# A change to a kernel

A Trainium2 kernel in raw Bass for eight cores. Each change is traced through the code before it is run; then its result is given, and at the end why.

## The inputs

From the reference program:

~~~python
kernel_name = 'mk_audio_tower_d1_tok_aud1d768_r4_ddd79c'
~~~

The reference program's inputs, by name, type and shape, before any split over the cores:

~~~text
x: float32 [8, 120000]
L0_tok_conv_w0: float32 [128, 1, 10]
L0_tok_ln_g0: float32 [128]
L0_tok_ln_b0: float32 [128]
L0_tok_conv_w1: float32 [128, 128, 3]
L0_tok_ln_g1: float32 [128]
L0_tok_ln_b1: float32 [128]
L0_tok_conv_w2: float32 [128, 128, 3]
L0_tok_ln_g2: float32 [128]
L0_tok_ln_b2: float32 [128]
L0_tok_conv_w3: float32 [128, 128, 3]
L0_tok_ln_g3: float32 [128]
L0_tok_ln_b3: float32 [128]
L0_tok_conv_w4: float32 [128, 128, 3]
L0_tok_ln_g4: float32 [128]
L0_tok_ln_b4: float32 [128]
L0_tok_conv_w5: float32 [128, 128, 2]
L0_tok_ln_g5: float32 [128]
L0_tok_ln_b5: float32 [128]
L0_tok_conv_w6: float32 [128, 128, 2]
L0_tok_ln_g6: float32 [128]
L0_tok_ln_b6: float32 [128]
L0_tok_fln_g: float32 [128]
L0_tok_fln_b: float32 [128]
L0_tok_proj_w: float32 [128, 192]
L0_tok_proj_b: float32 [192]
L0_attn_w_qkv: float32 [576, 192]
L0_attn_w_proj: float32 [192, 192]
L0_attn_b_proj: float32 [192]
L0_ffn_gate_weight: float32 [8, 192]
L0_ffn_gate_bias: float32 [8]
L0_ffn_w1: float32 [8, 128, 192]
L0_ffn_w2: float32 [8, 192, 128]
L0_ffn_w3: float32 [8, 128, 192]
L0_ffn_sw1: float32 [128, 192]
L0_ffn_sw2: float32 [192, 128]
L0_ffn_sw3: float32 [128, 192]
~~~

## The kernel

This version passes the check below. Parts that the changes do not touch are left out, as marked.

~~~python
import math
from contextlib import ExitStack
import numpy as np
import concourse.bass as bass
from concourse import mybir
f32 = mybir.dt.float32
f16 = mybir.dt.float16
bf16 = mybir.dt.bfloat16
i32 = mybir.dt.int32
ACT = mybir.ActivationFunctionType
ALU = mybir.AluOpType
AX = mybir.AxisListType
CH = 128
BATCH, POS_ALL = 8, 374
CORES = 8
POS = -(-POS_ALL // CORES)
POS_PAD = POS + 1
# ... lines 18 to 22 left out
STEPS = BATCH * POS_PAD * 64 // STEP0
# ... lines 24 to 27 left out
COLS = 512
XROWS = HALF * TAPS[0] * QUAD
SROWS = 3 * TAPS[0] * QUAD
X_LEN = STEP0 * (STEPS + 2) + 8
FRONT_SIZES = {"mask": XROWS, "chunk_sum": 8, "w0": CH, "w0_rows": QUAD * CH, "take_high": 1}
FRONT_COLS = sum(FRONT_SIZES.values())
FRONT_ENDS = np.cumsum(list(FRONT_SIZES.values())).tolist()
FRONT = {name: slice(end - size, end) for (name, size), end in zip(FRONT_SIZES.items(), FRONT_ENDS)}
# ... lines 36 to 40 left out
LAST = {G0: STEPS, G1: STEPS, G2: STEPS, G3: STEPS + 3}
UNITS = [("L0", 6), ("L0", 7), (G2, 0), (G2, 1), ("L0", 0), ("L0", 1), (G0, 0), ("L0", 2), (G0, 1), ("L0", 3),
         (G1, 0), ("L0", 4), (G1, 1), ("L0", 5), (G3, 0), (G3, 1)]
BEHIND = [1] * 4 + [0] * 12
UNIT = {kind: u for u, kind in enumerate(UNITS)}
BANK = [0, 1, 2, 0, 1, 2, 0, 1, 2, 0, 1, 2, 0, 1, 2, 1]
STAGE = [u % 4 for u in range(16)]
VECTOR_CASTS = [[], [UNIT[G2, 1]], [], [], [UNIT[G3, 0]]]
VECTOR_HIGH = [u for place in VECTOR_CASTS for u in place]
TILES = {G0: [(1, t) for t in range(8)], G1: [(1, t) for t in range(8, 16)],
# ... lines 51 to 57 stand in the diff
GRAM_OPS, GRAM_FROM = 7, 3
GRAM_LAST = STEPS - 2
GROUP_ROOT_AT = 480
G1_LINKS = 2 + GRAM_OPS
EARLY_OPS = 2
TAIL_STEPS = {3: (2, STEPS + 1), 4: (3, STEPS + 2), 5: (4, STEPS + 3)}
HALO_UNIT = [("L0", 7), (G1, 1), (G2, 1), (G3, 0), (G3, 1)]
def first_step(kind):
    return 0 if kind == "L0" else FIRST[kind]
def last_step(kind):
    return STEPS - 1 if kind == "L0" else LAST[kind]
# ... lines 69 to 79 left out
def half_order(s):
    return (1, 0) if s > STEPS else (0, 1)
# ... lines 82 to 85 left out
def step_count(g, s):
    return sum(x <= s for x, _ in halves(g))
# ... lines 88 to 90 left out
def halo_count(layer, n):
    return sum(halo_made(layer, x) for x in range(n + 1))
# ... lines 93 to 108 left out
def conv_tower(nc, d, keep):
    lasting, gain_s, WH, WL, H5, M, bias, ones, wt, loads, splits = keep
    ident, gains = lasting[:, 0:128], lasting[:, 128:144]
    ctx = ExitStack()
    with ctx:
        def sb(name, shape, dt=f32):
            return ctx.enter_context(nc.sbuf_tensor(name, shape, dt))
# ... lines 116 to 120 left out
        mask = front[0:XROWS, FRONT["mask"]]
# ... lines 122 to 140 left out
        S = sb("windows_stacked", [SROWS, HALF, COLS], f16)
# ... lines 142 to 153 left out
        A = [sb(f"gelu{k}", [128, COLS]) for k in range(4)]
# ... lines 155 to 235 left out
        def high_half(eng, u, n):
            s = n - BEHIND[u]
            eng.wait_ge(gelu_done, in_order(u, s))
# ... lines 239 to 241 left out
            if at >= FIRST[reader]:
                half = {G2: 0, G3: 1}.get(kind)
                eng.wait_ge(y_ready[reader], step_count(reader, at) if half is None else half_count(reader, at, half))
            for layer, last in enumerate(HALO_UNIT):
                if (kind, part) == last and halo_made(layer, s):
                    eng.wait_ge(halo[layer], halo_count(layer, s))
# ... lines 248 to 261 left out
        def wait_low(eng, u, s):
            n = in_order(u, s)
            if n > POOL_UNITS:
                eng.wait_ge(tail_low, n - POOL_UNITS)
            else:
                eng.wait_ge(low_done, n)
        def keep_halo(eng, layer, n, reader, count):
            if not halo_made(layer, n):
                return
            eng.wait_ge(y_ready[reader], count)
            wait_low(eng, UNIT[HALO_UNIT[layer]], n - 1)
# ... lines 273 to 275 left out
        def low_half(eng, u, n):
            s = n - BEHIND[u]
            eng.wait_ge(high_done[vector_high(u, s)], high_count(u, s))
            ops, done = (nc.vector, tail_low) if n > STEPS else (nc.gpsimd, low_done)
# ... lines 280 to 282 left out
            ins.then_inc(done, 1)
        @block.sync
        def _(sp):
# ... lines 286 to 322 left out
            for n in range(STEPS + 1):
                step(n)
                for dst, src, done in later[n * share:(n + 1) * share]:
                    sp.dma_start(dst, src).then_inc(done, 16)
# ... lines 327 to 331 left out
        def _(pe):
# ... lines 333 to 480 left out
            def turn_projection():
                pe.wait_ge(proj_c, 2)
                pe.wait_ge(xhl_done, GRAM_LAST + 2)
                pe.wait_ge(scaled[G2], step_count(G2, STEPS))
# ... lines 485 to 487 left out
                nc.tensor.transpose(join_turns[0:D2, 257:258], pbc[:, 128:D], ident[0:1, 0:1]).then_inc(proj_t, 1)
            def with_qkv(dst, w1, w2, cols):
                nc.tensor.matmul(dst, w1[:], wt["qkv1"][:, cols], start=True, stop=False)
                nc.tensor.matmul(dst, w2[:], wt["qkv2"][:, cols], start=False, stop=True).then_inc(qkv_made, 1)
# ... lines 492 to 531 left out
        def _(dve):
            done = [0]
            def chained(ins):
                done[0] += 1
                ins.then_inc(setup, 1)
                dve.wait_ge(setup, done[0])
# ... lines 538 to 549 left out
            nc.vector.tensor_tensor(gram[:], GB[0:XROWS, 0:XROWS], mask, ALU.mult).then_inc(w0_expanded, 1)
# ... lines 551 to 567 left out
            def gram_scale(g):
# ... lines 569 to 579 left out
                nc.vector.tensor_tensor(XHL[:, 1, :], scaled_windows, XHL[:, 0, :], ALU.subtract).then_inc(xhl_done, 1)
            every_square = stats[:].rearrange("p a (t x) -> p (a t) x", x=3)[:, :, 2]
            norm_links = {g: [0] for g in range(4)}
            def statistics(g, s, places, links, count):
                y = Y[YPAIR[g]]
                for p in sorted({n // 2 for n in places}):
                    if 2 * p + 1 in places:
                        pair = y[:, 2 * p:2 * p + 2, :].rearrange("p t c -> p c t")
                    else:
                        pair = y[:, 2 * p, :].unsqueeze(2).to_broadcast([128, CH, 2])
                    made = nc.vector.bn_stats(stats[:, p, :], pair)
                count[0] += 1
                made.then_inc(links, 1)
                dve.wait_ge(links, count[0])
            def scale(g, s, b):
# ... lines 595 to 627 left out
            def norm_half_ops(g, s, b, links, made):
                dve.wait_ge(y_ready[g], half_count(g, s, b))
                statistics(g, s, half_tiles(g, s, b), links, made)
                for op in rsqrt_ops(group_root[g], every_square[:, 4 * b:4 * b + 4], 4, 4 * b):
# ... lines 632 to 634 left out
                    dve.wait_ge(links, made[0])
# ... lines 636 to 653 left out
            nc.vector.tensor_tensor(WL[:, first, :], W[:, first, :], WH[:, first, :], ALU.subtract).then_inc(first_weights, 1)
# ... lines 655 to 679 left out
            def centre_projection():
# ... lines 681 to 688 left out
                out_bias, low = slice(3 * D, 5 * D), slice(32, BROWS)
                chained(nc.vector.tensor_copy(bias[:, out_bias], wt["out_bias"][:]))
                yield
                nc.vector.tensor_tensor(bias[low, out_bias], wt["out_bias"][low, :], bias[low, out_bias], ALU.subtract)
# ... lines 693 to 737 left out
        def _(act):
# ... lines 739 to 741 left out
            nc.scalar.activation(row_high[:], w0_rows, ACT.Copy).then_inc(row_link, 1)
            act.wait_ge(w_centred, 1)
            nc.scalar.activation(WH[:, TAPS[1]:, :], W[:, TAPS[1]:, :], ACT.Copy).then_inc(w_high, 1)
            act.wait_ge(lasting_in, 16)
            nc.scalar.activation(gain_s[:], gains[:, 0:8], ACT.Copy, scale=ROOT_CH).then_inc(gains_ready, 1)
            act.wait_ge(gains_ready, 1)
            act.wait_ge(act_zero, 2)
            def gelu(u, n):
# ... lines 750 to 754 left out
                for layer, _, c, cols in unit_target(u, s):
                    ins = nc.scalar.activation(A[STAGE[u]][:, c:c + cols], E[BANK[u]][:, c:c + cols], ACT.Gelu,
                                               scale=gain_s[:, layer:layer + 1], bias=gains[:, 8 + layer:9 + layer])
# ... lines 758 to 768 left out
            def split(n):
                act.wait_ge(raw_in, 16 * sum(len(srcs) for srcs, _, _ in splits))
                for k in SPLIT_STEPS.get(n, []):
                    nc.scalar.activation(splits[k][1][:], raw[k][:], ACT.Copy).then_inc(split_high, 1)
            def keep_projection():
                act.wait_ge(proj_t, 1)
                act.wait_ge(bias_cleared, 3)
                for dst, src in ((PT1[:], join_turns[:, 0:128]), (PT2[:], join_turns[0:D2, 128:256]),
                                 (PB1[:, 0:BROWS:32], join_turns[:, 256:257].to_broadcast([128, 2])),
                                 (PB2[:, 0:BROWS:32], join_turns[0:D2, 257:258].to_broadcast([D2, 2]))):
                    nc.scalar.activation(dst, src, ACT.Copy).then_inc(proj_k, 1)
            for n in range(STEPS + 1, STEPS + 4):
# ... lines 781 to 788 left out
                if n == STEPS + 1:
# ... lines 790 to 792 left out
                    nc.scalar.activation(bias[:, 0:D], join_bias_q, ACT.Copy).then_inc(bias_rounded, 1)
                    act.wait_ge(qkv_made, 3)
                    nc.scalar.activation(bias[:, D:3 * D], join_bias_kv, ACT.Copy).then_inc(bias_rounded, 1)
# ... lines 796 to 798 left out
        def _(pool):
# ... lines 800 to 825 left out
            nc.gpsimd.tensor_tensor(WL[:, rest, :], W[:, rest, :], WH[:, rest, :], ALU.subtract).then_inc(weights_ready, 1)
# ... lines 827 to 839 left out
            for n in range(STEPS + 1):
                step(n)
            for n in sorted(SPLIT_STEPS):
                for k in SPLIT_STEPS[n]:
# ... lines 844 to 846 left out
                    nc.gpsimd.tensor_tensor(lo[:], raw[k][0:p], hi[0:p], ALU.subtract)
D = 192
D2 = D - 128
GROUPS = 3
GPOS = POS_PAD // GROUPS
TOK = BATCH * GPOS
NTOK = GROUPS * TOK
BROWS = 33
HEADS, HD = 12, 16
SLOT = 32
CHUNK = 128 // SLOT
CHUNKS = HEADS // CHUNK
VSLOT = 4 * HD
VTILES = HEADS * VSLOT // 128
UNITS_VV = [(g, half, part) for g in range(GROUPS) for part in range(2) for half in range(2)]
VV_BANKS = [2, 3, 1]
TURN_BANKS = ((3, 1, 2), (0, 3, 1))
VT_VECTOR = ((0, 0), (0, 1), (1, 0), (1, 1))
VT_SCALAR = ((0, 2), (1, 2))
QS_AT, QD_AT, QX_AT = (2, 3), (3, 4), (4, 5)
QT_AT, QW_AT, QL_AT, MIX_AT, OVER_AT = 8, 9, 9, 11, 11
VV_FAR = 60000.0
FINAL_BANKS = (1, 2, 0)
KEPT = (4, 5)
MIX_BANKS = (6, 7, 0)
# ... lines 872 to 880 stand in the diff
EXPERT_ORDER = [EXPERTS] + list(range(EXPERTS))
# ... lines 882 to 889 stand in the diff
    ctx = ExitStack()
    with ctx:
        def sb(name, shape, dt=f32):
            return ctx.enter_context(nc.sbuf_tensor(name, shape, dt))
        B = [ctx.enter_context(nc.psum_tensor(f"bank{k}", [128, COLS], f32)) for k in range(8)]
        B16 = [b[:].bitcast(f16) for b in B]
        near_l = sb("same_position_left", [GPOS + 1, TOK], bf16)
        near_r = sb("same_position_right", [GPOS + 1, NTOK], bf16)
        TA = sb("normed_tokens", [TOK, GROUPS, 128])
        h6 = sb("h6", [128, NTOK])
        z = sb("z", [128, NTOK])
        h0 = sb("resid", [TOK, GROUPS, D])
        r2 = sb("attn_scale", [TOK, 4])
# ... lines 903 to 905 left out
        vhl = sb("values_high_low", [TOK, 2, GROUPS, HEADS, HD + 1], f16)
        vn = sb("values_normed", [TOK, GROUPS * HEADS, HD])
        VN = [sb(f"values_normed_halves{k}", [TOK, GROUPS, HEADS, VSLOT], f16) for k in range(2)]
        ident16 = sb("ident_f16", [128, 128], f16)
        Q = sb("queries", [GPOS, GROUPS, HEADS, SLOT])
        raw = sb("values_as_they_come", [TOK, GROUPS, D])
        v2 = sb("values_squared", [TOK, GROUPS, D])
        least = sb("least_squared_norm", [TOK, GROUPS])
        more, same = (sb(name, [TOK, GROUPS, EXPERTS, EXPERTS]) for name in ("ranks_above", "ranks_equal"))
        n2 = sb("value_norms", [TOK, GROUPS * HEADS])
        KT = [sb(f"keys_turned{c}", [128, NTOK]) for c in range(CHUNKS)]
        VT = [sb(f"values_turned{k}", [128, VTILES, NTOK], f16) for k in range(2)]
# ... lines 918 to 929 stand in the diff
        YS = sb("y_rest", [128, NTOK], f16)
        stats = sb("tstats", [TOK, 2, BN])
        rt = [sb(f"t_rsqrt{n}", [TOK, GROUPS * HEADS]) for n in range(3)]
        sc = sb("sc", [TOK, GROUPS, EXPERTS])
        biased = sb("biased", [TOK, GROUPS, EXPERTS])
        gs = sb("gs", [TOK, GROUPS, 4])
        gk = sb("gk", [TOK, GROUPS, 4])
        ek = sb("ek", [TOK, GROUPS, EXPERTS])
        em = sb("em", [TOK, GROUPS, EXPERTS])
        cw = sb("cw", [TOK, GROUPS, EXPERTS])
        wsum = sb("wsum", [TOK, GROUPS])
        sl = [sb(f"silu{k}", [128, NTOK]) for k in range(2)]
        U = [sb(f"hidden{k}", [128, NTOK]) for k in range(2)]
        UH = sb("hidden_high", [128, NFE, NTOK], f16)
# ... lines 944 to 954 stand in the diff
        def g_cols(g):
            return slice(g * TOK, (g + 1) * TOK)
        def query_weights_turned(g):
            return pair(P0_BANKS, g).rearrange("p (h q) -> p h q", h=HEADS)
        def turned_values(k, p):
            return B16[TURN_BANKS[k][p]][:, 0:2 * NTOK].rearrange("p (c t) -> p c t", c=2)
        def wait_hidden_low(eng, n):
            if n in VECTOR_UL:
                eng.wait_ge(S["hid_low_v"], VECTOR_UL.index(n) + 1)
            else:
                eng.wait_ge(S["hid_low"], n + 1)
        def pair(banks, g):
            return B[banks[g // 2]][:, g % 2 * D:g % 2 * D + D]
        @block.tensor
        def _(pe):
# ... lines 970 to 972 left out
            def turn(src, bank, width, sem_):
                for g in range(GROUPS):
                    last = nc.tensor.transpose(B[bank][0:width, g_cols(g)], src(g), ident[:])
                last.then_inc(sem_, 1)
            for g in range(GROUPS):
                k = 0
                for tap in range(TAPS[6]):
                    c = 257 + 2 * TOK * g + tap
                    for part, w in ((0, WH), (0, WL), (1, WH)):
                        last = nc.tensor.matmul(B[0][:, g_cols(g)], H5[:, part, c:c + 2 * TOK - 1:2], w[:, 14 + tap, :],
                                                start=(k == 0), stop=(k == 5))
                        k += 1
            last.then_inc(S["y6"], 1)
            keep_warm(FILL["layer 6 norm"])
            pe.wait_ge(S["t6"], 1)
            turn(lambda g: TA[:, g, :], 2, 128, S["e6"])
            keep_warm(FILL["layer 6 gelu"])
            pe.wait_ge(S["h6"], 1)
            for g in range(GROUPS):
                last = nc.tensor.transpose(B[3][:, g_cols(g)], h6[:, g_cols(g)], ident[:])
            last.then_inc(S["fl_in"], 1)
            keep_warm(FILL["last norm"])
            for g in range(GROUPS):
                pe.wait_ge(S["fl_t"], g + 1)
                nc.tensor.transpose(B[FINAL_BANKS[g]][:, 0:TOK], TA[:, g, :], ident[:]).then_inc(S["fl_e"], 1)
            for g in range(GROUPS):
# ... lines 999 to 1001 left out
                nc.tensor.matmul(o, ones[:], bias[:, 3 * D:4 * D], start=False, stop=True).then_inc(S["pj"], 1)
            for at, banks in ((D, (3, 2)), (0, (0, 1))):
                for g in range(GROUPS):
                    o = pair(banks, g)
                    nc.tensor.matmul(o, z[:, g_cols(g)], M[:, D + at:2 * D + at], start=True, stop=False)
                    nc.tensor.matmul(o, ones[:], bias[:, D + at:2 * D + at], start=False, stop=True).then_inc(S["qkv"], 1)
            for g in range(GROUPS):
                o = pair((6, 7), g)[0:GPOS, :]
                nc.tensor.matmul(o, z[:, g * TOK:g * TOK + GPOS], M[:, 0:D], start=True, stop=False)
                nc.tensor.matmul(o, ones[:, 0:GPOS], bias[:, 0:D], start=False, stop=True).then_inc(S["qkv"], 1)
# ... lines 1012 to 1015 left out
            pe.wait_ge(S["r2"], 1)
            again(0)
            again(1)
            pe.wait_ge(S["k_s"], GROUPS)
            pe.wait_ge(S["v_raw"], 2)
            for c in range(CHUNKS):
                turn(lambda g: K[:, g, CHUNK * c:CHUNK * (c + 1), :].rearrange("p h d -> p (h d)"), c, 128, S["kt"])
            pe.wait_ge(S["q_s"], GROUPS)
            for g in range(GROUPS):
                for c in range(CHUNKS):
                    n = g * CHUNKS + c
                    last = nc.tensor.transpose(B[7][:, n * GPOS:(n + 1) * GPOS],
                                               Q[:, g, CHUNK * c:CHUNK * (c + 1), :].rearrange("p h d -> p (h d)"),
                                               ident[0:GPOS, 0:GPOS])
            last.then_inc(S["qt"], 1)
            def query_scores(bank, chunks):
                rows = 64 * len(chunks)
                nc.tensor.matmul(B[bank][0:rows, 0:NTOK], near_l[:, 0:rows], near_r[:], start=True, stop=False)
                for c in chunks:
                    r = 64 * (c % 2)
                    for g in range(GROUPS):
                        last = nc.tensor.matmul(B[bank][r:r + 64, g_cols(g)],
                                                QB[:, g * CHUNKS + c, :, :].rearrange("p h q -> p (h q)"),
                                                KT[c][:, g_cols(g)], start=False, stop=(g == GROUPS - 1))
                last.then_inc(S["s0"], 1)
            again(2)
            pe.wait_ge(S["kt_s"], CHUNKS)
            for k in range(2):
                pe.wait_ge(S["mask"], k + 1)
                for made in ("vn", "vn_h") if k == 0 else ("vn_r",):
                    pe.wait_ge(S[made], 1)
                for p, bank in enumerate(TURN_BANKS[k]):
                    if k and p:
                        pe.wait_ge(S["vt_v"], p)
                    for c in range(2):
                        for g in range(GROUPS):
                            last = nc.tensor.transpose(B16[bank][:, c * NTOK + g * TOK:c * NTOK + (g + 1) * TOK],
                                                       VN[k][:, g, 4 * p + 2 * c:4 * p + 2 * c + 2, :].rearrange("p h d -> p (h d)"), ident16[:])
                    last.then_inc(S["vt"], 1)
            def vv_scores(n):
                g, half, third = UNITS_VV[n]
                bank = VV_BANKS[n % len(VV_BANKS)]
                rows = slice(VSLOT * half, VSLOT * (half + 1))
                if n < len(VV_BANKS):
# ... lines 1060 to 1066 stand in the diff
                                            start=True, stop=True)
                last.then_inc(S["vv"], 1)
            def query_weights_turn():
                pe.wait_ge(S["ex0"], 2)
                for g in range(GROUPS):
                    o = pair(P0_BANKS, g)
                    nc.tensor.transpose(o[:, 0:128], S0[:, 0, g_cols(g)], ident[:])
# ... lines 1074 to 1083 stand in the diff
                    nc.tensor.matmul(o, P[0][:, g, h, :], vhl[:, 0, g, h, :], start=True, stop=False)
                    nc.tensor.matmul(o, P[0][:, g, h, :], vhl[:, 1, g, h, :], start=False, stop=False)
                    last = nc.tensor.matmul(o, P[1][:, g, h, :], vhl[:, 0, g, h, :], start=False, stop=True)
                last.then_inc(S["av"], 1)
            for n in range(len(UNITS_VV)):
                vv_scores(n)
                for k, chunks in enumerate(((0, 1), (2,))):
                    if n == QS_AT[k]:
                        pe.wait_ge(S["qb"], CHUNK)
                        query_scores(6 + k, chunks)
                if n == QT_AT:
                    query_weights_turn()
                if n == MIX_AT:
                    mix(0)
# ... lines 1098 to 1110 stand in the diff
            mixed_turn(1)
            mixed_turn(GROUPS - 1)
            out_proj(0)
            out_proj(1)
            out_proj(GROUPS - 1)
            keep_warm(FILL["experts norm"])
            for g in range(GROUPS):
                pe.wait_ge(S["xn"], g + 1)
                for bank, width, cols in zip(NORMED_BANKS[g // 2], (128, D2), (slice(0, 128), slice(128, D))):
                    nc.tensor.transpose(B[bank][0:width, g_cols(g % 2)], xn[:, g, cols], ident).then_inc(S["yt"], 1)
            keep_warm(FILL["experts input"])
            pe.wait_ge(S["yl"], 4)
            for g in range(GROUPS):
                c = g_cols(g)
                o = B[6][:, g * EXPERTS:(g + 1) * EXPERTS]
                nc.tensor.matmul(o, YH[:, c], wt["gateah"][:], start=True, stop=False)
                nc.tensor.matmul(o, YH[:, c], wt["gateal"][:], start=False, stop=False)
                nc.tensor.matmul(o, YL[:, c], wt["gateah"][:], start=False, stop=False)
                nc.tensor.matmul(o, YS[:, c], wt["gatebh"][:], start=False, stop=False)
                last = nc.tensor.matmul(o, YS[0:D2, c], wt["gatebl"][:], start=False, stop=True)
            last.then_inc(S["gate"], 1)
            def hidden(n):
                e = EXPERT_ORDER[n]
                for bank, w, done, free in ((n % 2, "w1", "f1", "silu"), (2 + n % 2, "w3", "f3", "gated")):
                    if n >= 2:
                        pe.wait_ge(S[free], n - 1)
                    o = B[bank][:, 0:NTOK]
                    nc.tensor.matmul(o, wt[w + "ah"][:, e, :], YH[:], start=True, stop=False)
                    nc.tensor.matmul(o, wt[w + "ah"][:, e, :], YL[:], start=False, stop=False)
                    nc.tensor.matmul(o, wt[w + "al"][:, e, :], YH[:], start=False, stop=False)
                    nc.tensor.matmul(o, wt[w + "bh"][:, e, :], YS[:], start=False, stop=False)
                    nc.tensor.matmul(o, wt[w + "bl"][:, e, :], YS[0:D2, :], start=False, stop=True).then_inc(S[done], 1)
            def expert_out(n):
                e = EXPERT_ORDER[n]
                if n == 0:
                    pe.wait_ge(S["h0"], 2)
                elif n == 1:
                    pe.wait_ge(S["sig"], 1)
                elif n == NFE - 1:
                    pe.wait_ge(S["gated"], n)
                else:
                    pe.wait_ge(S["acc"], GROUPS * (n - 1))
                banks = out_banks(n)
                pe.wait_ge(S["hid_high"], n + 1)
# ... lines 1155 to 1159 left out
                for g in range(GROUPS):
                    nc.tensor.matmul(pair(banks, g), UL[:, n, g_cols(g)], wt["w2ah"][:, e, :],
                                     start=False, stop=(g != 0)).then_inc(S["fo"], 1)
# ... lines 1163 to 1170 left out
        def _(act):
            A = nc.scalar.activation
            act.wait_ge(S["e6"], 1)
            A(h6[:].rearrange("c (g b j) -> c b g j", g=GROUPS, b=BATCH),
              B[2][:, 0:NTOK].rearrange("c (b g j) -> c b g j", g=GROUPS, b=BATCH), ACT.Gelu, scale=gain_s[:, 6:7], bias=gains[:, 14:15]).then_inc(S["h6"], 1)
            for g in range(GROUPS):
                act.wait_ge(S["fl_e"], g + 1)
                A(z[:, g_cols(g)], B[FINAL_BANKS[g]][:, 0:TOK], ACT.Identity, scale=gain_s[:, 7:8], bias=gains[:, 15:16]).then_inc(S["z"], 1)
            act.wait_ge(S["tiny"], 1)
            A(tiny[:, 1:2], tiny[:, 0:1], ACT.Exp)
            for bank, some in ((3, slice(0, 2)), (2, slice(2, 3))):
                act.wait_ge(S["qkv"], some.stop)
                o = B[bank][:, 0:(some.stop - some.start) * D].rearrange("p (g c) -> p g c", c=D)
                A(v2[:, some, :], o, ACT.Square).then_inc(S["square"], 1)
                A(raw[:, some, :], o, ACT.Copy).then_inc(S["v_raw"], 1)
            act.wait_ge(S["r2"], 1)
            act.wait_ge(S["padded"], 3)
            for g in range(GROUPS):
                act.wait_ge(S["qkv"], GROUPS + max(g + 1, 2))
                A(K[:, g, :, 0:HD], pair((0, 1), g).rearrange("p (h d) -> p h d", h=HEADS), ACT.Copy,
                  scale=r2[:, g:g + 1]).then_inc(S["k_s"], 1)
            act.wait_ge(S["qkv"], 3 * GROUPS)
            for g in range(GROUPS):
                A(Q[:, g, :, 0:HD], pair((6, 7), g)[0:GPOS, :].rearrange("p (h d) -> p h d", h=HEADS), ACT.Copy,
                  scale=r2[0:GPOS, g:g + 1]).then_inc(S["q_s"], 1)
            act.wait_ge(S["kt"], 1)
            A(KT[0][:], B[0][:, 0:NTOK], ACT.Copy).then_inc(S["kt_s"], 1)
            act.wait_ge(S["vn_f"], 1)
            A(VN[0][:].rearrange("p g h d -> p (g h) d")[:, :, HD:2 * HD], vn[:], ACT.Copy).then_inc(S["vn_h"], 1)
            for c in range(1, CHUNKS):
                act.wait_ge(S["kt"], c + 1)
                A(KT[c][:], B[c][:, 0:NTOK], ACT.Copy).then_inc(S["kt_s"], 1)
            act.wait_ge(S["qt"], 1)
            for h in range(CHUNK):
                A(QB[:, :, h, :], B[7][:, 0:GROUPS * CHUNKS * GPOS].rearrange("p (n q) -> p n q", q=GPOS), ACT.Copy,
                  scale=wt["slots"][:, h:h + 1]).then_inc(S["qb"], 1)
            for k, p in VT_SCALAR:
                act.wait_ge(S["vt"], 3 * k + p + 1)
# ... lines 1209 to 1221 stand in the diff
                        A(S0[0:rows, k, :], S0[0:rows, k, :], ACT.Exp, scale=0.25).then_inc(S["ex0"], 1)
                if n == QW_AT:
                    for g in range(GROUPS):
                        act.wait_ge(S["p0t"], max(g + 1, 2))
                        A(P[0][:, g, :, 0:GPOS], query_weights_turned(g), ACT.Copy).then_inc(S["p0_high"], 1)
# ... lines 1227 to 1234 stand in the diff
                A(YH[:, cols], B[NORMED_BANKS[n][0]][:, wide], ACT.Copy).then_inc(S["yh"], 1)
                A(YS[0:D2, cols], B[NORMED_BANKS[n][1]][0:D2, wide], ACT.Copy).then_inc(S["yh"], 1)
            act.wait_ge(S["xn"], GROUPS)
            for n, some in enumerate((slice(0, 2), slice(2, 3))):
                A(h0[:, some, :], B[KEPT[n]][:, 0:(some.stop - some.start) * D].rearrange("p (g d) -> p g d", d=D), ACT.Copy).then_inc(S["h0"], 1)
            act.wait_ge(S["gate"], 1)
            A(sc[:], B[6][:, 0:GROUPS * EXPERTS].rearrange("p (g e) -> p g e", g=GROUPS), ACT.Sigmoid).then_inc(S["sig"], 1)
            for n in range(NFE):
                act.wait_ge(S["f1"], n + 1)
                if n >= 2:
                    act.wait_ge(S["gated"], n - 1)
                A(sl[n % 2][:], B[n % 2][:, 0:NTOK], ACT.Silu).then_inc(S["silu"], 1)
        @block.vector
        def _(dve):
# ... lines 1249 to 1254 left out
            def rsqrt(spare, source, n, low=None, eps=None, factor=1.0, dst=None, done=None):
# ... lines 1256 to 1269 left out
                chained(last) if done is None else last.then_inc(done, 1)
# ... lines 1271 to 1277 left out
            v.memset(tiny[:], 0.0).then_inc(S["tiny"], 1)
            dve.wait_ge(S["y6"], 1)
            token_stats(B[0][:, 0:256], B[0][:, 256:384], CH)
            r = rsqrt((0, NTOK), squares, 4, 0.0, EPS_SUM)
            v.tensor_tensor(TA[:], B[0][:, 0:NTOK].rearrange("p (g c) -> p g c", g=GROUPS),
                            r[:, 0:GROUPS].unsqueeze(2).to_broadcast([TOK, GROUPS, CH]), ALU.mult).then_inc(S["t6"], 1)
# ... lines 1284 to 1286 left out
            dve.wait_ge(S["fl_in"], 1)
            token_stats(B[3][:, 0:256], B[3][:, 256:384], CH)
            r = rsqrt((3, NTOK), squares, 4, 0.0, EPS_SUM)
            for g in range(GROUPS):
                v.tensor_scalar(TA[:, g, :], B[3][:, g_cols(g)], halves[:, g, 1:2], r[:, g:g + 1], ALU.subtract, ALU.mult)\
                    .then_inc(S["fl_t"], 1)
            dve.wait_ge(S["pj"], 2)
            v.bn_stats(stats[:, 0, :], B[KEPT[0]][:, 0:2 * D].rearrange("p (t c) -> p c t", t=2))
            dve.wait_ge(S["pj"], GROUPS)
            chained(v.bn_stats(stats[:, 1, :], B[KEPT[1]][:, 0:D].unsqueeze(2).to_broadcast([TOK, D, 2])))
            chained(v.tensor_scalar(least[:], squares[:, 0:GROUPS], D * 1e-5, 1e-12 / D, ALU.add, ALU.mult))
            rsqrt((KEPT[1], NTOK), squares, 4, 0.0, D * 1e-5, math.sqrt(D), r2[:], S["r2"])
            for n, some in enumerate((slice(0, 2), slice(2, 3))):
                dve.wait_ge(S["square"], n + 1)
                chained(v.reduce_sum(n2[:, some.start * HEADS:some.stop * HEADS], v2[:, some, :].rearrange("p g (h d) -> p (g h) d", h=HEADS), AX.X))
            n2g = n2[:].rearrange("p (g h) -> p g h", g=GROUPS)
            dve.wait_ge(S["v_raw"], 1)
            n2_max = B[3][:, NTOK:NTOK + GROUPS * HEADS]
            chained(v.tensor_tensor(n2_max.rearrange("p (g h) -> p g h", g=GROUPS), n2g,
                                    least[:].unsqueeze(2).to_broadcast([TOK, GROUPS, HEADS]), ALU.max))
            r = rsqrt((3, NTOK), n2_max, GROUPS * HEADS)
            dve.wait_ge(S["v_raw"], 2)
            v.tensor_tensor(vn[:], raw[:].rearrange("p g (h d) -> p (g h) d", h=HEADS),
                            r.unsqueeze(2).to_broadcast([TOK, GROUPS * HEADS, HD]), ALU.mult).then_inc(S["vn_f"], 1)
            dve.wait_ge(S["vn_f"], 1)
            first, second = (VN[k][:].rearrange("p g h d -> p (g h) d") for k in range(2))
            high, low = first[:, :, 0:HD], first[:, :, 2 * HD:3 * HD]
            chained(v.tensor_copy(high, vn[:]))
            v.tensor_tensor(low, vn[:], high, ALU.subtract).then_inc(S["vn"], 1)
            v.tensor_copy(second[:, :, 0:HD], high)
            v.tensor_copy(second[:, :, 2 * HD:3 * HD], high)
            dve.wait_ge(S["vn"], 1)
            v.tensor_copy(second[:, :, HD:2 * HD], low).then_inc(S["vn_r"], 1)
            for k, p in VT_VECTOR:
# ... lines 1321 to 1333 stand in the diff
            def query_softmax(k):
                rows = (128, 64)[k]
                dve.wait_ge(S["s0"], k + 1)
                scores = B[6 + k][0:rows, 0:NTOK].rearrange("p (g k) -> p g k", g=GROUPS)
                chained(v.reduce_max(m0[0:rows, k, :], scores, AX.X))
                v.tensor_tensor(S0[0:rows, k, :].rearrange("p (g k) -> p g k", g=GROUPS), scores,
                                m0[0:rows, k, :].unsqueeze(2).to_broadcast([rows, GROUPS, TOK]), ALU.subtract)\
                    .then_inc(S["s0in"], 1)
            def mixed_over_sum(g):
                dve.wait_ge(S["av"], g + 1)
# ... lines 1344 to 1346 left out
                                RZ[:, g, :].unsqueeze(2).to_broadcast([TOK, HEADS, HD]), ALU.mult).then_inc(S["o"], 1)
            for n in range(len(UNITS_VV)):
                split_unit(n)
                if n == OVER_AT:
                    mixed_over_sum(0)
                for k in range(2):
                    if n == QD_AT[k]:
                        query_softmax(k)
# ... lines 1355 to 1362 stand in the diff
                v.tensor_tensor(YL[:, cols], B[NORMED_BANKS[n][0]][:, wide], YH[:, cols], ALU.subtract).then_inc(S["yl"], 1)
                dve.wait_ge(S["yh"], 2 * n + 2)
                v.tensor_tensor(YS[D2:128, cols], B[NORMED_BANKS[n][1]][0:D2, wide], YS[0:D2, cols], ALU.subtract).then_inc(S["yl"], 1)
            dve.wait_ge(S["op"], 2)
            chained(v.bn_stats(stats[:, 0, :], B[KEPT[0]][:, 0:2 * D].rearrange("p (t c) -> p c t", t=2)))
            dve.wait_ge(S["op"], GROUPS)
            chained(v.bn_stats(stats[:, 1, :], B[KEPT[1]][:, 0:D].unsqueeze(2).to_broadcast([TOK, D, 2])))
            r = rsqrt((KEPT[1], NTOK), squares, 4, 0.0, D * 1e-5, math.sqrt(D))
            for g in range(GROUPS):
                v.tensor_scalar(xn[:, g, :], pair(KEPT, g), halves[:, g, 1:2], r[:, g:g + 1], ALU.subtract, ALU.mult).then_inc(S["xn"], 1)
            normed_low(0, slice(0, 2))
            normed_low(1, slice(2, 3))
            def gated(n):
                dve.wait_ge(S["silu"], n + 1)
                dve.wait_ge(S["f3"], n + 1)
                if n >= 2:
                    wait_hidden_low(dve, n - 2)
                v.tensor_tensor(U[n % 2][:], sl[n % 2][:], B[2 + n % 2][:, 0:NTOK], ALU.mult).then_inc(S["gated"], 1)
                dve.wait_ge(S["gated"], n + 1)
                v.tensor_copy(UH[:, n, :], U[n % 2][:]).then_inc(S["hid_high"], 1)
                if n in VECTOR_UL:
                    dve.wait_ge(S["hid_high"], n + 1)
                    v.tensor_tensor(UL[:, n, :], U[n % 2][:], UH[:, n, :], ALU.subtract).then_inc(S["hid_low_v"], 1)
            def add_expert(n):
                e = EXPERT_ORDER[n]
                for g in range(GROUPS):
                    dve.wait_ge(S["fo"], GROUPS * n + max(g + 1, 2))
                    if n:
                        dve.wait_ge(S["acc"], GROUPS * (n - 1) + g + 1)
                        ins = v.scalar_tensor_tensor(h0[:, g, :], pair(out_banks(n), g), cw[:, g, e:e + 1], h0[:, g, :],
                                                     ALU.mult, ALU.add)
                    else:
                        ins = v.tensor_tensor(h0[:, g, :], pair(out_banks(0), g), h0[:, g, :], ALU.add)
                    ins.then_inc(S["acc"], 1)
# ... lines 1397 to 1406 left out
            dve.wait_ge(S["sig"], 1)
            chained(v.tensor_tensor(biased[:], sc[:], wt["gate_b"][:].unsqueeze(1).to_broadcast([TOK, GROUPS, EXPERTS]), ALU.add))
# ... lines 1409 to 1417 left out
            before(em[:], ek[:], EXPERTS, order, (more, same))
            gated(1)
# ... lines 1420 to 1424 left out
            chained(v.tensor_tensor(cw[:], cw[:], wsum[:].unsqueeze(2).to_broadcast([TOK, GROUPS, EXPERTS]), ALU.mult))
            dve.wait_ge(S["h0"], 2)
            for n in range(2, NFE):
                gated(n)
                add_expert(n - 2)
            add_expert(NFE - 2)
            add_expert(NFE - 1)
        @block.gpsimd
        def _(pool):
            nc.gpsimd.memset(K[:], 0.0).then_inc(S["padded"], 1)
            nc.gpsimd.memset(V[:], 1.0).then_inc(S["padded"], 1)
            nc.gpsimd.memset(Q[:], 0.0).then_inc(S["padded"], 1)
            pool.wait_ge(S["tiny"], 1)
            for k in range(2):
                nc.gpsimd.tensor_tensor(VN[k][:].rearrange("p g h d -> p (g h) d")[:, :, 3 * HD:],
                                        wt["near_v"][:, k * GPOS:(k + 1) * GPOS].unsqueeze(1).to_broadcast([TOK, GROUPS * HEADS, GPOS]),
                                        no_bias[:].unsqueeze(1).to_broadcast([TOK, GROUPS * HEADS, GPOS]), ALU.add).then_inc(S["mask"], 1)
            flat = V[:].rearrange("p g h d -> p (g h d)")
            halves_v = vhl[:].rearrange("p k g h d -> p k (g h d)")
            pool.wait_ge(S["v_raw"], 2)
            pool.wait_ge(S["r2"], 1)
            pool.wait_ge(S["padded"], 2)
            nc.gpsimd.tensor_tensor(V[:, :, :, 0:HD], raw[:].rearrange("p g (h d) -> p g h d", h=HEADS),
                                    r2[:, 0:GROUPS].unsqueeze(2).unsqueeze(3).to_broadcast([TOK, GROUPS, HEADS, HD]), ALU.mult)\
                .then_inc(S["v_s"], 1)
            pool.wait_ge(S["v_s"], 1)
            nc.gpsimd.tensor_tensor(halves_v[:, 0, :], flat, no_bias[:].to_broadcast([TOK, GROUPS * HEADS * (HD + 1)]), ALU.add)\
# ... lines 1452 to 1461 stand in the diff
                pool.wait_ge(S["hid_high"], n + 1)
                nc.gpsimd.tensor_tensor(UL[:, n, :], U[n % 2][:], UH[:, n, :], ALU.subtract).then_inc(S["hid_low"], 1)
        @block.sync
        def _(sp):
            for n, gs_ in enumerate((slice(0, 2), slice(2, 3))):
                sp.wait_ge(S["acc"], GROUPS * (NFE - 1) + gs_.stop)
                sp.dma_start(out[gs_].rearrange("g p d -> p g d"), h0[:, gs_, :]).then_inc(out_left, 16)
            sp.wait_ge(out_left, 32)
# ... lines 1470 to 1479 stand in the diff
        def sb(name, shape, dt=f32):
            return ctx.enter_context(nc.sbuf_tensor(name, shape, dt))
        S = {n: ctx.enter_context(nc.semaphore("s_" + n)) for n in TOKEN_SIGNALS}
        link = ctx.enter_context(nc.semaphore("token_link"))
        out_left = ctx.enter_context(nc.semaphore("out_left"))
        lasting = sb("ident_and_gains", [128, 144])
        gain_s = sb("gain_scaled", [128, 8])
        WH = sb("conv_w_high", [128, 16, CH], f16)
        WL = sb("conv_w_low", [128, 16, CH], f16)
        M = sb("proj_qkv", [128, 3 * D])
        bias = sb("bias_rows", [BROWS, 5 * D], f16)
        ones = sb("ones", [BROWS, TOK], f16)
        H5 = sb("act5", [128, 2, (STEPS + 3) * 128], f16)
# ... lines 1493 to 1499 stand in the diff
        loads = [(wt[n][:], src[n]) for n in WEIGHTS]
        splits = []
        for n, shape in SPLIT.items():
            for part, rows in (("a", 128), ("b", D2))[:1 if n == "w2" else 2]:
                hi = sb(f"w_{n}{part}_high", [128, *shape], f16)
                lo = sb(f"w_{n}{part}_low", [rows, *shape], f16)
                wt[f"{n}{part}h"], wt[f"{n}{part}l"] = hi, lo
                srcs = [(0, d[n][0:128])] if part == "a" else [(0, d[n][128:D]), (D2, d[n][128:D])]
                splits.append((srcs, hi, lo))
        keep = (lasting, gain_s, WH, WL, H5, M, bias, ones)
        conv_tower(nc, d, (*keep, wt, loads, splits))
        tokens_part(nc, keep, wt, out, S, link, out_left)
def layout(inputs):
# ... lines 1513 to 1530 left out
    front[:XROWS, FRONT["mask"]] = chunk[:, None] == chunk[None, :]
# ... lines 1532 to 1537 left out
    out_bias = np.zeros((BROWS, 2 * D), np.float32)
    out_bias[[0, BROWS - 1]] = np.concatenate([f(t + "proj_b"), f("L0_attn_b_proj")])
    n = "L0_ffn_"
    both = lambda a, b, axes: np.concatenate([f(n + a), f(n + b)[None]], axis=0).transpose(axes)
# ... lines 1542 to 1549 left out
    earlier = np.tril(np.ones((EXPERTS, EXPERTS), np.float32), -1).reshape(1, -1)
    made = {
# ... lines 1552 to 1560 left out
    made = {k: np.ascontiguousarray(a) for k, a in made.items()}
# ... lines 1562 to 1576 left out
~~~

## The check

Each version is built for the chip and then run in the instruction-level simulator with its race detector on. The run must end, and the outputs must be finite and agree with the reference within bounds. A version can fail by a data race, a semaphore race, a deadlock, NaN or inf, wrong values, a read of memory that it has not written, or a refusal by the build. The simulator fills memory that was never written with NaN and refuses most reads of bytes that still belong to an earlier tile.

## Change 1, to the kernel above

~~~diff
--- before.py
+++ after.py
@@ -51,7 +51,7 @@
          G2: [(2, t) for t in range(8)],
          G3: [(3, t) for t in range(4)] + [(4, 0), (4, 1), (5, 0)]}
 YPAIR = {G0: 0, G1: 1, G3: 0, G2: 1}
-SPLIT_STEPS = {STEPS + 1: [0, 1, 2, 3, 4], STEPS + 2: [5, 6]}
+SPLIT_STEPS = {STEPS + 1: [0, 1, 2, 3, 4, 5, 6], STEPS + 2: [7, 8]}
 JOIN_STEP = STEPS
 FILL = {"layer 3 gelu": 8, "layer 4 norm": 6, "layer 4 gelu": 6, "layer 5 norm": 6, "layer 5 gelu": 6,
         "layer 6 norm": 10, "layer 6 gelu": 2, "last norm": 12, "experts norm": 8, "experts input": 4}
@@ -872,9 +872,7 @@
 P0_BANKS = (0, 7)
 MIXED_BANKS = (2, 3, 1)
 NORMED_BANKS = ((0, 1), (2, 3))
-PF = 6
-POOL_LOW = (0, 1, 3, 4, 6, 7, 9)
-SCALAR_HIGH = (2, 6, 10)
+VV_VECTOR = (5, 9)
 FAR = float(2.0 ** 100)
 EXPERTS, INTER = 8, 128
 NFE = EXPERTS + 1
@@ -882,8 +880,8 @@
 def out_banks(n):
     return (1, 3) if n == NFE - 1 else ((4, 5), (6, 7))[n % 2]
 VECTOR_UL = (NFE - 2, NFE - 1)
-TOKEN_SIGNALS = ("tiny y6 t6 e6 h6 fl_in fl_t fl_e z pj h0 r2 padded qkv v_s k_s q_s mask vn_f vn vn_h vn_r v_split p_high p_high_a p_low_v p_low_p kt kt_s qt qb vt vt_s vv ex "
-                 "s0 s0in ex0 p0t p0_high p0_low av o ot ot_s op xn yt yh yl gate sig f1 f3 silu gated hid_high hid_low hid_low_v fo acc square v_raw vt_v").split()
+TOKEN_SIGNALS = ("tiny y6 t6 e6 h6 fl_in fl_t fl_e z pj h0 r2 padded qkv v_s k_s q_s mask vn_f vn vn_h vn_r v_split p_high p_high_a p_low kt kt_s qt qb vt vt_s vv ex "
+                 "s0 s0in ex0 p0t p0_high p0_low av o ot ot_s ot_l op xn yt yh yl gate sig f1 f3 silu gated hid_high hid_low hid_low_v fo acc square v_raw vt_v").split()
 def tokens_part(nc, keep, wt, out, S, link, out_left):
     lasting, gain_s, WH, WL, H5, M, bias, ones = keep
     ident, gains = lasting[:, 0:128], lasting[:, 128:144]
@@ -918,12 +916,12 @@
         QB = sb("queries_by_head", [128, GROUPS * CHUNKS, CHUNK, GPOS])
         m0 = sb("query_max", [128, 2, GROUPS])
         S0 = sb("query_scores", [128, 2, NTOK])
-        Pf = [sb(f"weights_turned{k}", [TOK, CHUNKS, TOK])[:, :, GPOS:] for k in range(PF)]
         P = [sb(f"weights_turned_{name}", [TOK, GROUPS, HEADS, TOK], f16) for name in ("high", "low")]
         RZ = sb("one_over_sum", [TOK, GROUPS, HEADS])
         O = sb("mixed", [TOK, GROUPS, D])
-        XT1 = sb("mixed_turned1", [128, NTOK])
-        XT2 = sb("mixed_turned2", [D2, NTOK])
+        XH = sb("mixed_turned_high", [128, NTOK], f16)
+        XL = sb("mixed_turned_low", [128, NTOK], f16)
+        XS = sb("mixed_turned_rest", [128, NTOK], f16)
         xn = sb("xn", [TOK, GROUPS, D])
         YH = sb("y_high", [128, NTOK], f16)
         YL = sb("y_low", [128, NTOK], f16)
@@ -944,11 +942,10 @@
         UL = sb("hidden_low", [128, NFE, NTOK], f16)
         tiny = sb("table_probe", [1, 2])
         block = ctx.enter_context(nc.Block())
-        def low_count(n):
-            return sum((u in POOL_LOW) == (n in POOL_LOW) for u in range(n + 1))
-        def wait_high(eng, n):
-            eng.wait_ge(S["ex"], n + 1)
-            eng.wait_ge(S["p_high_a" if n in SCALAR_HIGH else "p_high"], sum((u in SCALAR_HIGH) == (n in SCALAR_HIGH) for u in range(n + 1)))
+        def high_weights_count(n):
+            return sum((u in VV_VECTOR) == (n in VV_VECTOR) for u in range(n + 1))
+        def unit_scores(n):
+            return B[VV_BANKS[n % len(VV_BANKS)]][:, 0:NTOK].rearrange("p (c q) -> p c q", c=CHUNKS)[:, :, GPOS:]
         def unit_weights(part, n):
             g, half, third = UNITS_VV[n]
             return P[part][:, g, 6 * third + half:6 * third + 6:2, GPOS:]
@@ -1060,7 +1057,7 @@
                     pe.wait_ge(S["vt_v"], 4)
                     pe.wait_ge(S["vt_s"], 2 if n == 2 else 1)
                 else:
-                    pe.wait_ge(S["ex"], n - len(VV_BANKS) + 1)
+                    pe.wait_ge(S["p_low"], n - len(VV_BANKS) + 1)
                 for k in range(3):
                     c = 3 * third + k
                     last = nc.tensor.matmul(B[bank][:, k * TOK:(k + 1) * TOK], VT[0][rows, c, g_cols(g)], VT[1][rows, c, g_cols(g)],
@@ -1074,10 +1071,7 @@
                     nc.tensor.transpose(o[:, 128:D], S0[0:64, 1, g_cols(g)], ident[0:64, 0:64]).then_inc(S["p0t"], 1)
             def mix(g):
                 pe.wait_ge(S["v_split"], 2)
-                for done, made in (("p_high", False), ("p_high_a", True)):
-                    pe.wait_ge(S[done], sum((u in SCALAR_HIGH) == made for u in range(CHUNK * (g + 1))))
-                pe.wait_ge(S["p_low_v"], sum(u not in POOL_LOW for u in range(CHUNK * (g + 1))))
-                pe.wait_ge(S["p_low_p"], sum(u in POOL_LOW for u in range(CHUNK * (g + 1))))
+                pe.wait_ge(S["p_low"], CHUNK * (g + 1))
                 pe.wait_ge(S["p0_low"], GROUPS if g else 1)
                 for h in range(HEADS):
                     o = B[MIX_BANKS[g]][:, h * (HD + 1):(h + 1) * (HD + 1)]
@@ -1098,13 +1092,19 @@
             def mixed_turn(g):
                 pe.wait_ge(S["o"], g + 1)
                 if g == GROUPS - 1:
-                    pe.wait_ge(S["ex"], len(UNITS_VV))
+                    pe.wait_ge(S["p_low"], len(UNITS_VV))
                 nc.tensor.transpose(B[MIXED_BANKS[g]][:, 0:TOK], O[:, g, 0:128], ident).then_inc(S["ot"], 1)
                 nc.tensor.transpose(B[MIXED_BANKS[g]][0:D2, TOK:2 * TOK], O[:, g, 128:D], ident).then_inc(S["ot"], 1)
             def out_proj(g):
+                c = g_cols(g)
+                o = pair(KEPT, g)
                 pe.wait_ge(S["ot_s"], 2 * (g + 1))
-                nc.tensor.matmul(pair(KEPT, g), XT1[:, g_cols(g)], wt["op1"][:], start=False, stop=False)
-                nc.tensor.matmul(pair(KEPT, g), XT2[:, g_cols(g)], wt["op2"][:], start=False, stop=(g != 0)).then_inc(S["op"], 1)
+                nc.tensor.matmul(o, XH[:, c], wt["woah"][:], start=False, stop=False)
+                nc.tensor.matmul(o, XH[:, c], wt["woal"][:], start=False, stop=False)
+                nc.tensor.matmul(o, XS[0:D2, c], wt["wobl"][:], start=False, stop=False)
+                pe.wait_ge(S["ot_l"], 2 * (g + 1))
+                nc.tensor.matmul(o, XL[:, c], wt["woah"][:], start=False, stop=False)
+                nc.tensor.matmul(o, XS[:, c], wt["wobh"][:], start=False, stop=(g != 0)).then_inc(S["op"], 1)
             mix(1)
             mix(GROUPS - 1)
             mixed_turn(0)
@@ -1209,13 +1209,9 @@
                 A(VT[k][:, 2 * p:2 * p + 2, :], turned_values(k, p), ACT.Copy).then_inc(S["vt_s"], 1)
             for n in range(len(UNITS_VV)):
                 act.wait_ge(S["vv"], n + 1)
-                if n >= len(Pf):
-                    m = n - len(Pf)
-                    act.wait_ge(S["p_low_p" if m in POOL_LOW else "p_low_v"], low_count(m))
-                scores = B[VV_BANKS[n % len(VV_BANKS)]][:, 0:NTOK].rearrange("p (c q) -> p c q", c=CHUNKS)[:, :, GPOS:]
-                if n in SCALAR_HIGH:
-                    A(unit_weights(0, n), scores, ACT.Exp, scale=0.25).then_inc(S["p_high_a"], 1)
-                A(Pf[n % len(Pf)], scores, ACT.Exp, scale=0.25).then_inc(S["ex"], 1)
+                if n not in VV_VECTOR:
+                    A(unit_weights(0, n), unit_scores(n), ACT.Exp, scale=0.25).then_inc(S["p_high_a"], 1)
+                A(unit_scores(n), unit_scores(n), ACT.Exp, scale=0.25).then_inc(S["ex"], 1)
                 for k, rows in enumerate((128, 64)):
                     if n == QX_AT[k]:
                         act.wait_ge(S["s0in"], k + 1)
@@ -1227,8 +1223,8 @@
             A(tiny[:, 1:2], tiny[:, 0:1], ACT.Sigmoid)
             for g in range(GROUPS):
                 act.wait_ge(S["ot"], 2 * (g + 1))
-                A(XT1[:, g_cols(g)], B[MIXED_BANKS[g]][:, 0:TOK], ACT.Copy).then_inc(S["ot_s"], 1)
-                A(XT2[:, g_cols(g)], B[MIXED_BANKS[g]][0:D2, TOK:2 * TOK], ACT.Copy).then_inc(S["ot_s"], 1)
+                A(XH[:, g_cols(g)], B[MIXED_BANKS[g]][:, 0:TOK], ACT.Copy).then_inc(S["ot_s"], 1)
+                A(XS[0:D2, g_cols(g)], B[MIXED_BANKS[g]][0:D2, TOK:2 * TOK], ACT.Copy).then_inc(S["ot_s"], 1)
             for n, some in enumerate((slice(0, 2), slice(2, 3))):
                 cols, wide = slice(some.start * TOK, some.stop * TOK), slice(0, (some.stop - some.start) * TOK)
                 act.wait_ge(S["yt"], 2 * some.stop)
@@ -1321,13 +1317,11 @@
                 dve.wait_ge(S["vt"], 3 * k + p + 1)
                 v.tensor_copy(VT[k][:, 2 * p:2 * p + 2, :], turned_values(k, p)).then_inc(S["vt_v"], 1)
             def split_unit(n):
-                if n not in SCALAR_HIGH:
-                    dve.wait_ge(S["ex"], n + 1)
-                    v.tensor_copy(unit_weights(0, n), Pf[n % len(Pf)]).then_inc(S["p_high"], 1)
-                if n not in POOL_LOW:
-                    wait_high(dve, n)
-                    v.tensor_tensor(unit_weights(1, n), Pf[n % len(Pf)], unit_weights(0, n), ALU.subtract)\
-                        .then_inc(S["p_low_v"], 1)
+                dve.wait_ge(S["ex"], n + 1)
+                if n in VV_VECTOR:
+                    v.tensor_copy(unit_weights(0, n), unit_scores(n)).then_inc(S["p_high"], 1)
+                dve.wait_ge(S["p_high" if n in VV_VECTOR else "p_high_a"], high_weights_count(n))
+                v.tensor_tensor(unit_weights(1, n), unit_scores(n), unit_weights(0, n), ALU.subtract).then_inc(S["p_low"], 1)
             def query_weights_low(g):
                 dve.wait_ge(S["p0_high"], max(g + 1, 2))
                 v.tensor_tensor(P[1][:, g, :, 0:GPOS], query_weights_turned(g), P[0][:, g, :, 0:GPOS], ALU.subtract).then_inc(S["p0_low"], 1)
@@ -1355,8 +1349,15 @@
                 if n == QL_AT:
                     for g in range(GROUPS):
                         query_weights_low(g)
+            def mixed_low(g):
+                dve.wait_ge(S["ot_s"], 2 * g + 1)
+                v.tensor_tensor(XL[:, g_cols(g)], B[MIXED_BANKS[g]][:, 0:TOK], XH[:, g_cols(g)], ALU.subtract).then_inc(S["ot_l"], 1)
+                dve.wait_ge(S["ot_s"], 2 * g + 2)
+                v.tensor_tensor(XS[D2:128, g_cols(g)], B[MIXED_BANKS[g]][0:D2, TOK:2 * TOK], XS[0:D2, g_cols(g)], ALU.subtract).then_inc(S["ot_l"], 1)
             mixed_over_sum(1)
             mixed_over_sum(GROUPS - 1)
+            for g in range(GROUPS):
+                mixed_low(g)
             def normed_low(n, some):
                 cols, wide = slice(some.start * TOK, some.stop * TOK), slice(0, (some.stop - some.start) * TOK)
                 dve.wait_ge(S["yh"], 2 * n + 1)
@@ -1452,10 +1453,6 @@
                 .then_inc(S["v_split"], 1)
             pool.wait_ge(S["v_split"], 1)
             nc.gpsimd.tensor_tensor(halves_v[:, 1, :], flat, halves_v[:, 0, :], ALU.subtract).then_inc(S["v_split"], 1)
-            for n in POOL_LOW:
-                wait_high(pool, n)
-                nc.gpsimd.tensor_tensor(unit_weights(1, n), Pf[n % len(Pf)], unit_weights(0, n), ALU.subtract)\
-                    .then_inc(S["p_low_p"], 1)
             for n in range(NFE):
                 if n in VECTOR_UL:
                     continue
@@ -1470,10 +1467,10 @@
 JOIN_LOADS = 5
 WEIGHTS = {
     "proj": [128, D], "proj_b": [1, D], "qkv1": [128, 3 * D], "qkv2": [D2, 3 * D],
-    "out_bias": [BROWS, 2 * D], "op1": [128, D], "op2": [D2, D], "gate_b": [TOK, EXPERTS],
+    "out_bias": [BROWS, 2 * D], "gate_b": [TOK, EXPERTS],
     "earlier": [TOK, EXPERTS * EXPERTS], "slots": [128, CHUNK], "near_l": [GPOS + 1, TOK], "near_r": [GPOS + 1, NTOK], "near_v": [TOK, 2 * GPOS],
 }
-SPLIT = {"gate": [EXPERTS], "w1": [NFE, INTER], "w3": [NFE, INTER], "w2": [NFE, D]}
+SPLIT = {"gate": [EXPERTS], "wo": [D], "w1": [NFE, INTER], "w3": [NFE, INTER], "w2": [NFE, D]}
 def audio_tower(nc, d, out):
     ctx = ExitStack()
     with ctx:
@@ -1493,7 +1490,7 @@
         wt = {n: sb("w_" + n, shape, f32) for n, shape in WEIGHTS.items()}
         src = {
             "proj": d["proj"], "proj_b": d["proj_b"], "qkv1": d["wqkv"][0:128, :], "qkv2": d["wqkv"][128:D, :],
-            "op1": d["wo"][0:128, :], "op2": d["wo"][128:D, :], "out_bias": d["out_bias"],
+            "out_bias": d["out_bias"],
             "gate_b": d["gate_b"], "earlier": d["earlier"],
             "slots": d["slots"], "near_l": d["near_l"], "near_r": d["near_r"], "near_v": d["near_v"],
         }
~~~

### Trace

1. The diff, in order.
 - `SPLIT_STEPS`: splits 0..6 at STEPS+1, splits 7 and 8 at STEPS+2.
 - `PF`, `POOL_LOW`, `SCALAR_HIGH` go; `VV_VECTOR = (5, 9)` comes.
 - Signals: `p_low_v`, `p_low_p` become `p_low`; `ot_l` is added.
 - SBUF: `Pf` goes; `XT1`, `XT2` become f16 `XH`, `XL`, `XS`.
 - Helpers: `high_weights_count` and `unit_scores` (banks 2, 3, 1).
 - Tensor: `vv_scores` and `mixed_turn` wait on `p_low`; `mix` waits on one count; `out_proj` has five f16 products.
 - Scalar: the exponent goes to P[0] and in place in PSUM; XH and XS are written.
 - Vector: `split_unit` reads PSUM; new `mixed_low`.
 - Pool: the low-half loop goes.
 - Weights: `op1`, `op2` become a split `wo`.

2. Weight splits. With `wo`, `splits` holds gate a/b, wo a/b, w1 a/b, w3 a/b and w2 a: nine entries, indices 0..8. `SPLIT_STEPS` names all nine once. The scalar engine waits for `16 * sum(len(srcs) ...)`, computed from the list. The allocation of `raw` and the division of `later` are in lines left out. Space: the two fp32 `op` tensors took 768 B each per partition, and the four f16 `wo` tensors take 384 B each, so 1536 B either way. `XT1` and `XT2` took 3072 B against 2304 B now, and six `Pf` buffers go. These tensors do not grow.

3. Projection operands. `XS` rows 0..63 hold the high rest and 64..127 the low rest. `wobh` has 128 rows, with `d["wo"][128:D]` loaded at row 0 and at row D2=64. `XS` against `wobh` therefore gives high×high plus low×high. `XS[0:D2]` meets the 64-row `wobl`. The first three products read only scalar-written bytes of `XH` and `XS`, behind `ot_s` 2(g+1); XL and the low part of XS come after `ot_l` 2(g+1). Every row has a writer before it is read.

4. Unit counts. `UNITS_VV` has 12 units, four per group. For n=0 `high_weights_count` is 1 on `p_high_a`; for n=5 it is 1 on `p_high`; for n=9 it is 2; for n=11 it is 10 of the non-vector units. Both counters are raised in those orders by one engine each. `p_low` is raised only by the vector engine, once per unit. `mix(0)` waits 4, `mix(1)` 8, `mix(2)` 12, and each low half follows its high half. The counts match.

5. Bank reuse by units. Unit 3 takes bank 2 again and waits `p_low` >= 1, raised by unit 0's subtraction after its last bank read. Unit 7 waits 5, unit 11 waits 9. Does the scalar engine still use the bank then? Vector waits `ex` >= n+1, and the in-place exponent is that unit's last scalar access, so scalar is finished. The two scalar instructions, a read and then an in-place fp32 write, walk the same pattern; the write does not feed the earlier read. Vector's subtraction has one PSUM input and one SBUF input, which is legal.

6. Could the tighter release deadlock? Tensor issues unit 2 and query scores 0, then unit 3 and query scores 1. Vector finishes unit 3, then runs softmax 0; scalar waits for it only after its unit 4. Scalar's wait `s0in` >= 2 after unit 5 needs vector to pass unit 4, whose `ex` 5 is already issued. At 8 tensor waits `ex0` >= 2, produced at scalar's n=5. At 9 `p0t` 3 exists and `p0_high` follows. At 11 `mix(0)` comes after unit 11's scores, so vector reaches `mixed_over_sum(0)`. No cycle appears.

7. Banks 2, 3, 1 in `mixed_turn`. Tensor passes `mix(2)`, hence `p_low` 12, before `mixed_turn(0)`. All unit reads of these banks are over.

8. The new `mixed_low`. Scalar, after `ot` >= 2(g+1), issues
 `A(XH[:, g_cols(g)], B[MIXED_BANKS[g]][:, 0:TOK], ...)` and then `A(XS[0:D2, g_cols(g)], B[MIXED_BANKS[g]][0:D2, TOK:2 * TOK], ...)`, each raising `ot_s`. Vector does `dve.wait_ge(S["ot_s"], 2 * g + 1)` and reads `B[MIXED_BANKS[g]][:, 0:TOK]`. For g=0 the wait is 1, satisfied by XH alone. Is the XS read of bank 2 ordered with vector's read of bank 2? The wait for 2g+2 comes only after that first vector read. Both accesses lie in one 2 KiB bank, columns 0..127 and 128..255, and both cover partitions 0..63. Nothing holds them apart.

9. Does something earlier on vector delay it past XS? For g=2, `mixed_turn(2)` waits `o` >= 3, so vector has already issued its last `mixed_over_sum` and goes through g=0 and g=1 to wait for `ot_s` >= 5. XH for g=2 raises 5, and XS on bank 1 is queued directly behind it. Both engines may then run on bank 1 together. The same pattern holds for g=1 on bank 3. No semaphore from XS reaches vector's first read in any trip.

10. Are two reads a conflict? The Trainium skill's PSUM page states that two engines on the same bank × quadrant at once raise a collision, reads against reads included, even at disjoint columns. The neighbouring lines keep to this: `query_weights_low` waits `max(g + 1, 2)` on `p0_high`, so both scalar reads of bank 0 end first, although g=0's data needs only one. `normed_low` uses the same 2n+1 form, but its two scalar copies read different banks, `NORMED_BANKS[n][0]` and `[1]`. The copied form meets a layout here with both parts in one bank.

11. The remaining place: vector's second read, of columns TOK:2*TOK, waits for 2g+2. The scalar engine's next group uses another bank, so that read is clear. Later `NORMED_BANKS` writes to banks 1, 2 and 3 wait for `xn`, which vector issues after `mixed_low`.

12. Weighing. Counts, deadlock, weight layout and operand legality all close. What stays open is the unordered pair of accesses to one PSUM bank, scalar's XS copy against vector's XL subtraction, repeated in all three groups and likely to overlap in time. The values would be right otherwise, so a report of a PSUM bank conflict is the expected first failure. The remaining doubt is whether two reads are reported.

Verdict before the run: it fails with a data race (chance of passing: 22 in 100).

### Result

The version failed with a data race.

~~~text
PsumBankConflict: PSUM bank conflict (core 0): DVE READ(bank2) and the earlier Activation READ(bank2) both use PSUM bank 2, partitions 0-31, and nothing orders them: the earlier instruction is Activation instruction #262 and engine DVE is only synchronized with Activation instructions through #261.
Prior Instruction I-5144 : ACT Activation out=[dt.float16@mixed_turned_rest_set:[[384, 64], [1, 128]]] in=[dt.float32@bank2_set+128:[[512, 64], [1, 128]], 0, 1, 0] func=ActivationFunctionType.Copy  update:S[s_ot_s]++1
Current Instruction I-5370 : DVE TensorTensor wait:S[s_ot_s]>=1 out=[dt.float16@mixed_turned_low_set:[[384, 128], [1, 128]]] in=[dt.float32@bank2_set:[[512, 128], [1, 128]], dt.float16@mixed_turned_high_set:[[384, 128], [1, 128]]] op=AluOpType.subtract  update:S[s_ot_l]++1
~~~

## Trying a fix

Step 8 found this. Activation #262 is the `XS` copy of group 0 from bank 2; `s_ot_s>=1` orders the DVE subtraction only through #261, the `XH` copy. The first wait in `mixed_low` must count both scalar copies of its group, making the second wait redundant.

~~~diff
--- before.py
+++ after.py
@@ -1351,7 +1351,6 @@
                         query_weights_low(g)
             def mixed_low(g):
-                dve.wait_ge(S["ot_s"], 2 * g + 1)
+                dve.wait_ge(S["ot_s"], 2 * g + 2)
                 v.tensor_tensor(XL[:, g_cols(g)], B[MIXED_BANKS[g]][:, 0:TOK], XH[:, g_cols(g)], ALU.subtract).then_inc(S["ot_l"], 1)
-                dve.wait_ge(S["ot_s"], 2 * g + 2)
                 v.tensor_tensor(XS[D2:128, g_cols(g)], B[MIXED_BANKS[g]][0:D2, TOK:2 * TOK], XS[0:D2, g_cols(g)], ALU.subtract).then_inc(S["ot_l"], 1)
             mixed_over_sum(1)
~~~

At 2, 4 and 6 on `ot_s`, both scalar reads of the group's bank have ended before vector touches it. The next group's copies use another bank. Scalar's copies depend only on `ot`, whose transposes need nothing from `mixed_low`, so the larger count cannot close a cycle. No space or signal total changes. The remaining risk is a second fault behind the first, in the `wo` layout or weight splits that rest partly on left-out lines; it seems small. Chance of passing: 90 in 100.

The patched version passed the check.

The run confirms that both copies counted before the first read satisfy the check; the patched version was not run on a chip. The patch cures the fault and adds no more order than this bank layout needs. It gives up the overlap of vector's first subtraction with the `XS` copy; the rest of the change stays. The forecast's remaining doubt, on weight layout and splits, rested partly on left-out lines, and the pass removes it for this check.

## Why change 1 failed

The rule that decides the case is on the Trainium skill's PSUM page: two engines on one bank and quadrant need an order, even for two reads of different columns. A chip would be harmed where the reads overlap, since the page measured the error and wrong data for a ScalarE read beside a VectorE read. Before the change only the scalar engine read the turned mix in these banks.

The trace in hindsight. The verdict was right. Steps 8 to 10 decided it, and they hold. Recounted, the first waits 1, 3 and 5, the banks 2, 3 and 1, and the unit counts 1, 1, 2 and 10 hold as well. The doubt in step 12, whether two reads are reported, is settled: they are. The patched version differs from the failing one in `mixed_low` alone, so its pass supports the finding that counts, deadlock, weights and operands are clean under this check. Step 2 left the `raw` allocation and the division of `later` to left-out lines. The message reports bank 2 alone; the same unordered pair in banks 3 and 1 follows from the code.

To carry over. When a new vector read of PSUM is gated on the first of two scalar copies, check whether the second copy reads the same bank and quadrant. If it does, something must order the second copy and the vector read, even though the data needs only the first copy; a wait that covers both copies is one way. The same holds for any two engines that access one bank and quadrant.
